# A change to a kernel

A Trainium2 kernel in raw Bass. Each change is traced through the code before it is run; then its result is given, and at the end why.

## The inputs

From the reference program:

~~~python
kernel_name = 'mk_adaln_ffn_d1_seqx_r2_4e7306'
~~~

The reference program's inputs, by name, type and shape:

~~~text
x: float32 [16, 512, 1024]
cond_1024: float32 [16, 512]
L0_cond_W3: float32 [512, 1024]
L0_cond_b3: float32 [1024]
L0_cond_W2: float32 [1024, 1024]
L0_cond_b2: float32 [1024]
L0_ffn_W_base: float32 [1024, 1024]
L0_ffn_b_base: float32 [1024]
L0_ffn_A_s: float32 [1024, 16]
L0_ffn_B_s: float32 [16, 1024]
L0_ffn_A_r: float32 [6, 1024, 16]
L0_ffn_B_r: float32 [6, 16, 1024]
L0_ffn_W_router: float32 [1024, 6]
L0_ffn_b_router: float32 [6]
~~~

## The kernel

This version passes the check below. Parts that the changes do not touch are left out, as marked.

~~~python
from contextlib import ExitStack
import concourse.bass as bass
from concourse import mybir
F32 = mybir.dt.float32
F32R = mybir.dt.float32r
ALU = mybir.AluOpType
ACT = mybir.ActivationFunctionType
AX = mybir.AxisListType
P = 128
NPROD = 7
H = 4
G11, G22, G12, G21 = range(4)
ONTO = (2, 3, 4, 6)
BATCH_OF = {G11: 0, G21: 0, G12: 1, G22: 1}
HALF_OF = {G11: 0, G21: 1, G12: 0, G22: 1}
C11, C12, C22, C21 = range(4)
GB, GA = range(2)
Q11, Q12, Q21, Q22 = range(4)
def adaln_ffn(nc, xT, condT, w3, w2, b2, wbase, bbase, acat, bcat, brouter, outT, E, R):
    NB, K, _, T = xT.shape
    NP = NB // 2
    D = K * P
    QK = w3.shape[1]
    AC = P
    assert E + (E + 1) * R <= AC
    TT = T // P
    HALF = K // 2
# ... lines 28 to 30 left out
    y_dram = nc.dram_tensor("y_scratch", (NB, K, P, T), F32, kind="Internal").ap()
    hw_dram = nc.dram_tensor("hw_scratch", (NB, AC, T), F32, kind="Internal").ap()
    logits_dram = nc.dram_tensor("logits_scratch", (NB, E, T), F32, kind="Internal").ap()
    gates_dram = nc.dram_tensor("gates_scratch", (NB, E, T), F32, kind="Internal").ap()
    with ExitStack() as ctx:
        def sb(name, shape, dt=F32, stack=ctx):
            return stack.enter_context(nc.sbuf_tensor(name, shape, dt))
        def sem(name):
            return ctx.enter_context(nc.semaphore(name))
        act_hi = sb("act_hi", [P, 2 * H, T], F32R)
        act_lo = sb("act_lo", [P, 2 * H, T], F32R)
        src = sb("src", [P, 4 * H, T])
# ... lines 43 to 45 left out
        buf3_lo = sb("buf3_lo", [P, H, T], F32R, rounded)
        rounded.close()
        buf1 = sb("buf1", [P, H, T])
        buf2 = sb("buf2", [P, H, T])
        buf3 = sb("buf3", [P, H, T])
        early = ExitStack()
        sb("early_pad0", [P, 3 * H, T], F32, early)
        w3_raw = sb("w3_raw", [P, 2, QK, D // 2], F32, early)
# ... lines 54 to 60 stand in the diff
        b3_sb = cond_b3[:, QK * NB:QK * NB + K]
        early.close()
        early = ExitStack()
        sb("early_pad2", [P, 4 * H, T], F32, early)
        s2 = sb("s2", [P, H, T], F32, early)
        sb("early_pad3", [P, (NPROD - 5) * H, T], F32, early)
        sb("early_pad4", [P, 4 * H, T], F32, early)
        s12 = sb("s12", [P, H, T], F32, early)
        r21 = sb("r21", [P, H, T], F32, early)
        r22 = sb("r22", [P, H, T], F32, early)
        early.close()
        early = ExitStack()
        wh_raw = sb("wh_raw", [P, NPROD, H, T], F32, early)
        wl_raw = sb("wl_raw", [P, NPROD, H, T], F32, early)
        early.close()
        w_hi = sb("w_hi", [P, NPROD, H, T], F32R)
        w_lo = sb("w_lo", [P, NPROD, H, T], F32R)
        stage1 = ExitStack()
        yhi = sb("yhi", [P, 2, T], F32R, stage1)
        a_hi = sb("a_hi", [P, K * AC], F32R, stage1)
        a_lo = sb("a_lo", [P, K * AC], F32R, stage1)
        h_sb = [sb("h_b", [AC, T], F32, stage1)]
        beats = sb("beats", [P, TT, E, E], F32, stage1)
# ... lines 84 to 96 stand in the diff
        earlier = sb("earlier", [P, E, E], F32, stage1)
        logits = sb("logits", [P, E, TT], F32, stage1)
        ex = sb("ex", [P, E, TT], F32, stage1)
        wtok = sb("wtok", [P, E, TT], F32, stage1)
        rank = sb("rank", [P, TT, E], F32, stage1)
        lmax = sb("lmax", [P, TT], F32, stage1)
        den = sb("den", [P, TT], F32, stage1)
        bb_sb = sb("bb_sb", [P, K], F32, stage1)
        stage1.close()
        stage1 = ExitStack()
        a_raw = sb("a_raw", [P, K * AC], F32, stage1)
        stage1.close()
        stage2 = ExitStack()
        sb("pad5", [P, D], F32, stage2)
        low_raw = sb("low_raw", [AC, D], F32, stage2)
# ... lines 112 to 114 left out
        stage2.close()
        low_hi = sb("low_hi", [AC, D], F32R)
        low_lo = sb("low_lo", [AC, D], F32R)
        ha_hi = sb("ha_hi", [AC, T], F32R)
        ha_lo = sb("ha_lo", [AC, T], F32R)
        hb_lo = sb("hb_lo", [AC, T], F32R)
        hb_hi = sb("hb_hi", [AC, T], F32R)
        hd = sb("hd", [AC, T])
# ... lines 123 to 138 stand in the diff
        w2_hi_done = sem("w2_hi_done")
        s4_hi_done = sem("s4_hi_done")
        s3_hi_done = sem("s3_hi_done")
        a22_hi_done = sem("a22_hi_done")
        w2_lo_done = sem("w2_lo_done")
        s2_hi_done = sem("s2_hi_done")
        s1_hi_done = sem("s1_hi_done")
        s1_made = sem("s1_made")
        s2_made = sem("s2_made")
        s4_made = sem("s4_made")
        s3_made = sem("s3_made")
# ... lines 150 to 158 stand in the diff
        t1_made = sem("t1_made")
        t2_made = sem("t2_made")
        t3_made = sem("t3_made")
        t4_made = sem("t4_made")
        hi_done = sem("hi_done")
        lo_done = sem("lo_done")
        op_used = sem("op_used")
        bank_done = sem("bank_done")
# ... lines 167 to 217 left out
        last_half_stored = sem("last_half_stored")
        def slot(g, n, k):
            return H * ((g + n) % 2) + k
        def op_no(g, n, k):
            return OPS * g + H * n + k + 1
        def used_no(g, n, k):
            return (H - 1) * (NPROD * g + n) + k + 1
        def group_no(g, n, j):
# ... lines 226 to 233 stand in the diff
            return 2 * i + w + 1
        def loads(g, q, n=0):
            if g < NP:
                return 16 * (g + 1)
            return 16 * (NP + {G11: 1, G21: 1, G12: 3, G22: 2}[q] * (g - NP) + n + 1)
        tile = lambda q, k: H * q + k
        STEPS = 10
        WB_ORDER = (0, 1, 3, 2, 4, 5, 6)
# ... lines 242 to 244 left out
        def _(sp):
            def load_x(i, q, k):
                sp.dma_start(src[:, tile(q, k), :], xT[2 * i + BATCH_OF[q], H * HALF_OF[q] + k]
                             ).then_inc(x_loaded[tile(q, k)], 16)
            def load_y(p, q, k):
                if q == G11:
# ... lines 251 to 257 left out
                sp.dma_start(src[:, tile(q, k), :], y_dram[2 * p + BATCH_OF[q], H * HALF_OF[q] + k]
                             ).then_inc(x_loaded[tile(q, k)], 16)
            def load_next(i, q, k):
                if i < LAST:
                    load_x(i + 1, q, k)
                else:
                    load_y(0, q, k)
            def load_w3(h, k):
                sp.dma_start(w3_raw[:, h, k], w3[h, k]).then_inc(w3_loaded[h * QK + k], 16)
            def load_w2(q, raw, k):
                sp.dma_start(raw[:, k, :], w2[q // 2, H * (q % 2) + k]).then_inc(w2_loaded[H * min(q, Q21) + k], 16)
            def load_quadrant(out, q, done):
                first = K * (q // 2) + H * (q % 2)
                sp.dma_start(out, wbase[first:first + H].rearrange("k p w -> p k w")).then_inc(done, 16)
            def store_logits(i, w):
                sp.wait_ge(h_copied, gate_no(i, w))
                sp.dma_start(logits_dram[2 * i + (w == GB)], h_sb[w][0:E, :]).then_inc(logits_stored, 16)
# ... lines 275 to 285 left out
            def load_grow(i, w):
# ... lines 287 to 289 left out
                    sp.wait_ge(hw_ready, n - 1)
                else:
                    sp.wait_ge(grow_set, 2)
                for e in range(E):
                    sp.dma_start(grow[E + e * R:E + (e + 1) * R, :],
                                 gates_dram[2 * i + (w == GB), e].partition_broadcast(R)).then_inc(grow_loaded, 16)
            def store_hw(i, w):
                sp.wait_ge(hw_ready, gate_no(i, w))
# ... lines 298 to 309 stand in the diff
            for k in range(H):
                load_x(0, G12, k)
            for k in range(H):
                load_x(0, G22, k)
            for k in range(H):
                load_w2(Q21, r21, k)
                load_w2(Q22, r22, k)
            sp.dma_start(b2_sb[:], b2).then_inc(bias_loaded, 16)
# ... lines 318 to 323 left out
            def pair(i):
# ... lines 325 to 328 left out
                if last:
                    sp.wait_ge(bank_done, group_no(i, 0, H - 1))
                    load_quadrant(wl_raw[:, 0], Q11, wl_loaded[0])
# ... lines 332 to 360 left out
                for k in range(H):
                    sp.wait_ge(lo_done, op_no(i, 5, k))
                    load_next(i, G11, k)
# ... lines 364 to 370 left out
                if last:
                    sp.wait_ge(wb_s1, H)
                    load_quadrant(wh_raw[:, 2], Q11, wh_loaded[2])
                    load_quadrant(wl_raw[:, 4], Q12, wl_loaded[4])
                for k in range(H):
                    sp.wait_ge(lo_done, op_no(i, 6, k))
                    load_next(i, G21, k)
# ... lines 378 to 385 left out
                sp.dma_start(y_dram[2 * i + 1, K - 1], buf3[:, H - 1, :]).then_inc(buf3_stored[H - 1], 16)
                if i == 0:
                    load_next(0, G12, H - 1)
                if last:
                    sp.wait_ge(bank_done, group_no(i, 5, H - 1))
                    load_quadrant(wl_raw[:, 5], Q11, wl_loaded[5])
# ... lines 392 to 417 left out
            def pair2(p):
# ... lines 419 to 434 left out
                for k in range(H):
                    sp.wait_ge(lo_done, op_no(g, 3, k))
                    sp.dma_start(src[:, tile(G12, k), :], xT[2 * p, k]).then_inc(x_loaded[tile(G12, k)], 16)
# ... lines 438 to 443 left out
                for k in range(H):
                    sp.wait_ge(lo_done, op_no(g, 4, k))
                    sp.dma_start(src[:, tile(G22, k), :], xT[2 * p, H + k]).then_inc(x_loaded[tile(G22, k)], 16)
                for j in range(H):
                    sp.wait_ge(c11_out, four(p, j))
                    sp.dma_start(outT[2 * p, j], buf1[:, j, :]).then_inc(buf1_stored[j], 16)
                    sp.dma_start(src[:, tile(G12, j), :], xT[2 * p + 1, H + j]).then_inc(x_loaded[tile(G12, j)], 16)
                for j in range(H):
                    sp.wait_ge(buf1_stored[j], 16 * (2 * g + 1))
                    sp.dma_start(buf1[:, j, :], xT[2 * p + 1, j]).then_inc(x12_loaded[j], 16)
                if p == 0:
                    store_gates(LAST, GA)
                if more:
                    for k in range(H):
                        sp.wait_ge(lo_done, op_no(g, 5, k))
                        load_y(p + 1, G11, k)
# ... lines 460 to 467 left out
                if more:
# ... lines 469 to 471 left out
                    for k in range(H):
                        sp.wait_ge(lo_done, op_no(g, 6, k))
                        load_y(p + 1, G21, k)
# ... lines 475 to 483 left out
                pair2(p)
            sp.wait_ge(c21_done, four(ALL - 1, H - 1))
            sp.dma_start(outT[2 * LAST, K - 1, :, 0:T // 2], buf2[:, H - 1, 0:T // 2]).then_inc(buf2_stored[H - 1], 16)
            sp.wait_ge(last_half_stored, 16)
            for j in range(H):
                sp.wait_ge(buf1_stored[j], 16 * 2 * ALL)
                sp.wait_ge(buf2_stored[j], 16 * ALL)
# ... lines 491 to 504 stand in the diff
                for k in ks:
# ... lines 506 to 512 stand in the diff
            def shift2_of(i, ks=range(H)):
                k = ks[-1]
                pool.wait_ge(shift_made[G22], four(i, k))
                pool.wait_ge(shift_made[G12], four(i, k))
                nc.gpsimd.tensor_tensor(shift2[:, ks[0]:k + 1], shift[:, H * G22 + ks[0]:H * G22 + k + 1],
                                        shift[:, H * G12 + ks[0]:H * G12 + k + 1], ALU.subtract
                                        ).then_inc(shift2_made, len(ks))
            def w2_high(n, raw, k):
                nc.gpsimd.tensor_copy(w_hi[:, n, k, :], raw[:, k, :]).then_inc(w2_hi_done, 1)
            for k in range(H):
                pool.wait_ge(w2_loaded[H * Q12 + k], 16)
                w2_high(1, r12, k)
            for k in range(H):
                shift_of(0, G21, (k,))
# ... lines 527 to 531 left out
            for i in range(1, NP):
                shift_of(i, G22)
                shift_of(i, G11)
                shift_of(i, G12)
                shift2_of(i)
                shift_of(i, G21)
        @block.scalar
        def _(act):
            def x_scale(i, q, k):
                t = tile(q, k)
# ... lines 542 to 547 stand in the diff
            def free(g, n, k):
                if k < H - 1:
                    act.wait_ge(op_used, used_no(g, n, k) - 2 * (H - 1))
                else:
                    act.wait_ge(bank_done, group_no(g, n, H - 1) - 2 * H)
            def high(g, n, k, first=False):
                func, source, shifted = ACT.Copy, src, False
                if n == 2:
                    source, t = buf3, k
                else:
                    q = {0: G11, 1: G21, 3: G12, 4: G22, 5: G11, 6: G21}[n]
# ... lines 559 to 570 left out
                else:
                    act.wait_ge(x_loaded[t], loads(g, q))
                    func = ACT.Copy if n == 0 else ACT.Relu
                if not first:
                    free(g, n, k)
                if shifted:
                    nc.scalar.activation(act_hi[:, slot(g, n, k), :], source[:, t, :], ACT.Identity,
                                         bias=shift[:, t:t + 1]).then_inc(hi_done, 1)
                else:
                    nc.scalar.activation(act_hi[:, slot(g, n, k), :], source[:, t, :], func).then_inc(hi_done, 1)
            def y_high(i, c, j):
                func = ACT.Copy
# ... lines 583 to 598 left out
            def copy_p0(g, j):
# ... lines 600 to 604 left out
                nc.scalar.activation(buf1[:, j, :], ps[:, j, :], ACT.Copy).then_inc(p0_copied, 1)
            def copy_u2(g, j):
# ... lines 607 to 611 left out
                nc.scalar.activation(buf2[:, j, :], ps[:, j, :], ACT.Copy).then_inc(u2_copied, 1)
            def copy_u4(g, j):
                act.wait_ge(bank_done, group_no(g, 3, j))
                if g == 0:
                    nc.scalar.activation(src[:, tile(G12, j), :], ps[:, j, :], ACT.Copy).then_inc(u4_copied, 1)
# ... lines 617 to 620 left out
                nc.scalar.activation(buf3[:, j, :], ps[:, j, :], ACT.Copy).then_inc(u4_copied, 1)
# ... lines 622 to 624 left out
            def c12(i, j):
# ... lines 626 to 628 left out
                nc.scalar.activation(buf1[:, j, :], ps[:, j, :], ACT.Relu, bias=b2_sb[:, j:j + 1]
                                     ).then_inc(c12_done, 1)
            def copy_h(i, w):
                act.wait_ge(y_used, y_no(i, C22 if w == GB else C21, H - 1))
                if i > 0:
                    act.wait_ge(hw_stored[w], 16 * i)
                nc.scalar.activation(h_sb[w][:], ps[0:AC, H_BANK[w], :], ACT.Copy).then_inc(h_copied, 1)
            def exponent(i, w):
# ... lines 637 to 675 stand in the diff
            high(0, 1, H - 1, True)
            for k in range(H):
                x_scale(0, G22, k)
            for j in range(H):
                copy_p0(0, j)
            def sum_high(n, raw, k):
                act.wait_ge(s2_made if n == 2 else s1_made, k + 1)
                nc.scalar.activation(w_hi[:, n, k, :], raw[:, k, :], ACT.Copy
# ... lines 684 to 691 left out
            nc.scalar.activation(a_hi[:], a_raw[:], ACT.Copy).then_inc(a_hi_made, 1)
            act.wait_ge(bias_loaded, 16 * 3)
            def wb_high(n, k):
# ... lines 695 to 705 left out
                nc.scalar.activation(w_hi[:, n, k, :], wl_raw[:, 2 if n == 3 else n, k, :], ACT.Copy
                                     ).then_inc(wb_hi_done, 1)
            def s3_high(k):
                act.wait_ge(s3_made, k + 1)
                nc.scalar.activation(w_hi[:, 5, k, :], r21[:, k, :], ACT.Copy).then_inc(s3_hi_done, 1)
            def pair(i):
# ... lines 712 to 722 left out
                if i == 0:
# ... lines 724 to 727 left out
                    for k in range(H):
                        act.wait_ge(s4_made, k + 1)
                        act.wait_ge(w2_lo_done, 2 * H + k + 1)
                        nc.scalar.activation(w_hi[:, 4, k, :], r12[:, k, :], ACT.Copy).then_inc(s4_hi_done, 1)
# ... lines 732 to 752 left out
                    for k in range(H):
                        act.wait_ge(w2_lo_done, 4 * H + k + 1)
                        nc.scalar.activation(w_hi[:, 6, k, :], r22[:, k, :], ACT.Copy).then_inc(a22_hi_done, 1)
# ... lines 756 to 758 left out
                    for k in range(H):
                        x_scale(1, G22, k)
                    y_high(0, C12, 3)
                    y_high(0, C22, 0)
                    for k in range(H):
                        x_scale(1, G11, k)
# ... lines 765 to 771 left out
                    for k in range(H):
                        x_scale(1, G21, k)
                else:
# ... lines 775 to 801 left out
                    for j in range(H):
# ... lines 803 to 807 left out
                        if not last:
                            x_scale(i + 1, G22, j)
# ... lines 810 to 812 left out
                    for j in range(H):
# ... lines 814 to 816 left out
                        if not last:
                            x_scale(i + 1, G11, j)
# ... lines 819 to 821 left out
                    for j in range(H):
# ... lines 823 to 825 left out
                        if not last:
                            x_scale(i + 1, G21, j)
# ... lines 828 to 831 left out
            def lr_high_a(p):
# ... lines 833 to 835 left out
                nc.scalar.activation(ha_hi[:], ha_raw[:], ACT.Copy).then_inc(lr_hi_done, 1)
            def lr_high_b(p):
# ... lines 838 to 842 left out
                nc.scalar.activation(hb_hi[:], hb_raw[:], ACT.Copy).then_inc(lr_hi_done, 1)
            def lr_high_d(p):
                act.wait_ge(hd_made, p + 1)
                act.wait_ge(lr_done, four(p, H - 1))
                nc.scalar.activation(ha_hi[:], hd[:], ACT.Copy).then_inc(lr_hi_done, 1)
            def pair2(p):
# ... lines 849 to 866 left out
                if p == 0:
                    exponent(LAST, GB)
                    act.wait_ge(low_loaded, 16)
                    nc.scalar.activation(low_hi[:], low_raw[:], ACT.Copy).then_inc(low_hi_done, 1)
# ... lines 871 to 896 left out
                        lr_high_d(p)
                if p < LAST:
                    for j in range(H):
                        high(g + 1, 0, j)
            for p in range(NP):
                pair2(p)
            act.wait_ge(c21_done, four(ALL - 1, H - 1) + 1)
            act.dma_start(outT[2 * LAST, K - 1, :, T // 2:T], buf2[:, H - 1, T // 2:T]).then_inc(last_half_stored, 16)
# ... lines 905 to 918 stand in the diff
                                        ALU.subtract).then_inc(w2_lo_done, 1)
            def w2_low(n, raw, ks=range(H)):
                for k in ks:
                    if n == 4:
                        dve.wait_ge(s4_hi_done, k + 1)
                    elif n == 5:
                        dve.wait_ge(s3_hi_done, k + 1)
                    elif n == 6:
# ... lines 927 to 933 left out
            def low(g, n, k):
                s = slot(g, n, k)
                if n == 2:
                    source = buf3[:, k, :]
                else:
                    t = tile({0: G11, 1: G21, 3: G12, 4: G22, 5: G11, 6: G21}[n], k)
                    source = src[:, t, :]
                dve.wait_ge(hi_done, op_no(g, n, k))
                if g < NP and n in (0, 1, 3, 4):
                    nc.vector.scalar_tensor_tensor(act_lo[:, s, :], source, shift[:, t:t + 1],
                                                   act_hi[:, s, :].bitcast(F32), ALU.add,
                                                   ALU.subtract).then_inc(lo_done, 1)
                elif g >= NP and n in (1, 4):
                    nc.vector.scalar_tensor_tensor(act_lo[:, s, :], source, 0.0, act_hi[:, s, :].bitcast(F32),
                                                   ALU.max, ALU.subtract).then_inc(lo_done, 1)
                else:
                    nc.vector.tensor_tensor(act_lo[:, s, :], source, act_hi[:, s, :].bitcast(F32),
                                            ALU.subtract).then_inc(lo_done, 1)
            def t1(g, k):
# ... lines 953 to 960 stand in the diff
                else:
                    dve.wait_ge(x_loaded[t], loads(g, G12))
                    dve.wait_ge(x_loaded[a], loads(g, G11))
                    nc.vector.tensor_tensor(src[:, t, :], src[:, t, :], src[:, a, :], ALU.subtract
                                            ).then_inc(t1_made, 1)
            def t2(g, k):
                dve.wait_ge(t1_made, four(g, k))
# ... lines 968 to 971 left out
                if g < NP:
                    dve.wait_ge(shift2_made, four(g, k))
                    nc.vector.scalar_tensor_tensor(buf3[:, k, :], src[:, tile(G22, k), :], shift2[:, k:k + 1],
                                                   src[:, tile(G12, k), :], ALU.add, ALU.subtract
                                                   ).then_inc(t2_made, 1)
                else:
                    dve.wait_ge(x_loaded[tile(G22, k)], loads(g, G22))
                    nc.vector.scalar_tensor_tensor(buf3[:, k, :], src[:, tile(G22, k), :], 0.0,
                                                   src[:, tile(G12, k), :], ALU.max, ALU.subtract).then_inc(t2_made, 1)
            def t3(g, k):
                t = tile(G11, k)
                dve.wait_ge(t2_made, four(g, k))
                if g < NP:
                    nc.vector.scalar_tensor_tensor(src[:, t, :], buf3[:, k, :], shift[:, t:t + 1], src[:, t, :],
                                                   ALU.subtract, ALU.subtract).then_inc(t3_made, 1)
                else:
                    nc.vector.tensor_tensor(src[:, t, :], buf3[:, k, :], src[:, t, :], ALU.subtract
                                            ).then_inc(t3_made, 1)
            def t4(g, k):
                dve.wait_ge(lo_done, op_no(g, 1, k))
                if g < NP:
                    t = tile(G21, k)
                    nc.vector.scalar_tensor_tensor(src[:, t, :], src[:, t, :], shift[:, t:t + 1], buf3[:, k, :],
                                                   ALU.add, ALU.subtract).then_inc(t4_made, 1)
                else:
                    nc.vector.scalar_tensor_tensor(src[:, tile(G21, k), :], src[:, tile(G21, k), :], 0.0,
                                                   buf3[:, k, :], ALU.max, ALU.subtract).then_inc(t4_made, 1)
            def add_bank(bank, bias, buf, done):
                nc.vector.scalar_tensor_tensor(buf, ps[:, bank, :], bias, buf, ALU.add, ALU.add).then_inc(done, 1)
            def c11(g, j):
                dve.wait_ge(p0_copied, four(g, j))
                dve.wait_ge(bank_done, group_no(g, 1, j))
                bias = b2_sb if g < NP else bb_sb
                add_bank(Z_BANK + (j % 2 if g > 0 else j), bias[:, j:j + 1], buf1[:, j, :], c11_done)
            def c22(g, j):
                dve.wait_ge(u4_copied, four(g, j))
                dve.wait_ge(bank_done, group_no(g, 5, j))
                bias = b2_sb if g < NP else bb_sb
                if g == 0:
                    dve.wait_ge(t4_made, j + 1)
                    nc.vector.scalar_tensor_tensor(buf3[:, j, :], ps[:, j, :], bias[:, H + j:H + j + 1],
                                                   src[:, tile(G12, j), :], ALU.add, ALU.add).then_inc(c22_done, 1)
                else:
                    add_bank(j, bias[:, H + j:H + j + 1], buf3[:, j, :], c22_done)
            def c21(g, j):
                dve.wait_ge(u2_copied, four(g, j))
                dve.wait_ge(bank_done, group_no(g, 6, j))
                bias = b2_sb if g < NP else bb_sb
                add_bank(j, bias[:, H + j:H + j + 1], buf2[:, j, :], c21_done)
# ... lines 1021 to 1038 left out
            over_experts = [P, TT, E]
            pairs = [P, TT, E, E]
            by_token = lambda v: v[:].rearrange("p e t -> p t e")
            def gate_logits(i, w):
# ... lines 1043 to 1045 left out
                nc.vector.tensor_tensor(tok, tok, br_sb[:, :].unsqueeze(1).to_broadcast(over_experts),
                                        ALU.add).then_inc(gate_step, 1)
# ... lines 1048 to 1052 left out
            def gate_weights(i, w):
# ... lines 1054 to 1063 left out
                then_next(nc.vector.tensor_tensor(gates, gates, den[:, :].unsqueeze(2).to_broadcast(over_experts),
                                                  ALU.mult))
# ... lines 1066 to 1069 left out
                then_next(nc.vector.tensor_tensor(
                    ties[:], ties[:], earlier[:, :, :].unsqueeze(1).to_broadcast(pairs), ALU.mult))
                then_next(nc.vector.tensor_tensor(beats[:], beats[:], ties[:], ALU.add))
                then_next(nc.vector.reduce_sum(rank[:], beats[:], axis=AX.X))
                if n > 1:
                    dve.wait_ge(gates_stored, 16 * (n - 1))
                nc.vector.scalar_tensor_tensor(by_token(wtok), rank[:], 1.5, gates, ALU.is_lt, ALU.mult
                                               ).then_inc(gates_ready, 1)
                assert step[0] == STEPS
            def gate_apply(i, w):
                n = gate_no(i, w)
                h = h_sb[w]
# ... lines 1082 to 1111 stand in the diff
                    low(0, 1, k - 1)
            t1(0, 0)
            low(0, 1, H - 1)
            for k in range(1, H):
                t1(0, k)
            def sums(k):
                dve.wait_ge(w2_loaded[H * Q21 + k], 32)
                nc.vector.tensor_tensor(s12[:, k, :], r21[:, k, :], r22[:, k, :], ALU.add).then_inc(s1_made, 1)
                dve.wait_ge(s1_made, k + 1)
                nc.vector.tensor_tensor(s2[:, k, :], s12[:, k, :], r11[:, k, :], ALU.subtract).then_inc(s2_made, 1)
            sums(0)
            for k in range(H):
                t2(0, k)
                if k + 1 < H:
                    sums(k + 1)
# ... lines 1127 to 1133 stand in the diff
                    low(0, 3, k)
                c11(0, 0)
                c11(0, 1)
                for k in range(H):
                    dve.wait_ge(s2_made, k + 1)
                    dve.wait_ge(w2_lo_done, H + k + 1)
                    nc.vector.tensor_tensor(r12[:, k, :], r12[:, k, :], s2[:, k, :], ALU.subtract).then_inc(s4_made, 1)
                for k in range(H):
                    w2_low(4, r12, (k,))
                    low(0, 4, k)
# ... lines 1144 to 1150 left out
                for k in range(H):
                    nc.vector.tensor_tensor(r21[:, k, :], r11[:, k, :], r21[:, k, :], ALU.subtract).then_inc(s3_made, 1)
# ... lines 1153 to 1158 left out
                for j in range(H):
                    low(0, 5, j)
# ... lines 1161 to 1168 left out
                low(0, 6, 0)
                low(0, 6, 1)
                y_low(0, C12, 2)
                low(0, 6, 2)
                low(0, 6, 3)
# ... lines 1174 to 1180 left out
            def wb_sum_1(k):
                dve.wait_ge(wl_loaded[2], 16)
                dve.wait_ge(wh_loaded[2], 16)
                nc.vector.tensor_tensor(wl_raw[:, 2, k, :], wl_raw[:, 2, k, :], wh_raw[:, 2, k, :],
                                        ALU.add).then_inc(wb_s1, 1)
# ... lines 1186 to 1200 left out
            def pair(i):
                if i == 0:
                    first_pair()
                else:
                    c21(i - 1, H - 1)
                    y_low(i - 1, C21, 0)
                    for j in range(H):
                        low(i, 1, j)
# ... lines 1209 to 1211 left out
                    for j in range(H):
                        low(i, 2, j)
# ... lines 1214 to 1219 left out
                    for j in range(H):
                        low(i, 3, j)
# ... lines 1222 to 1225 left out
                    for j in range(H):
                        low(i, 4, j)
# ... lines 1228 to 1236 left out
                    for j in range(H):
                        low(i, 5, j)
# ... lines 1239 to 1247 left out
                    for j in range(H):
                        low(i, 6, j)
# ... lines 1250 to 1261 left out
                if i == 0:
                    c21(0, 0)
                    y_low(0, C22, 1)
                    low(1, 0, 0)
                    t1(1, 0)
                    low(1, 0, 1)
                    y_low(0, C22, 2)
                    c21(0, 1)
                    low(1, 0, 2)
                    y_low(0, C22, 3)
                    low(1, 0, 3)
# ... lines 1273 to 1275 left out
                else:
                    for j in range(H):
                        low(i + 1, 0, j)
# ... lines 1279 to 1307 left out
            def c11_add_low(p, j):
                dve.wait_ge(c11_done, four(NP + p, j))
                dve.wait_ge(lr_done, four(p, j))
                nc.vector.tensor_tensor(buf1[:, j, :], ps[:, Z_BANK + j % 2, :], buf1[:, j, :],
                                        ALU.add).then_inc(c11_low, 1)
            def c11_add_x(p, j):
                dve.wait_ge(c11_low, four(p, j))
                dve.wait_ge(x_loaded[tile(G12, j)], loads(NP + p, G12, 1))
                nc.vector.tensor_tensor(buf1[:, j, :], src[:, tile(G12, j), :], buf1[:, j, :],
                                        ALU.add).then_inc(c11_out, 1)
# ... lines 1318 to 1321 left out
            def u4_add_x(p, j):
                dve.wait_ge(u4_copied, four(NP + p, j))
                dve.wait_ge(x_loaded[tile(G12, j)], loads(NP + p, G12, 2))
                nc.vector.tensor_tensor(buf3[:, j, :], src[:, tile(G12, j), :], buf3[:, j, :],
                                        ALU.add).then_inc(x22_added, 1)
            def u2_add_x(p, j):
                dve.wait_ge(u2_copied, four(NP + p, j))
                dve.wait_ge(x_loaded[tile(G22, j)], loads(NP + p, G22, 1))
                nc.vector.tensor_tensor(buf2[:, j, :], src[:, tile(G22, j), :], buf2[:, j, :],
                                        ALU.add).then_inc(x21_added, 1)
            def pair2(p):
# ... lines 1333 to 1336 left out
                for j in range(H):
                    low(g, 1, j)
# ... lines 1339 to 1341 left out
                for j in range(H):
                    low(g, 2, j)
# ... lines 1344 to 1358 left out
                for j in range(H):
                    low(g, 3, j)
# ... lines 1361 to 1369 left out
                for j in range(H):
                    low(g, 4, j)
# ... lines 1372 to 1379 left out
                if p == 0:
                    for k in range(H):
                        wb_sum_3(k)
                    for j in range(H):
                        low(g, 5, j)
                        wb_low(5, j)
                for j in range(H):
                    if p > 0:
                        low(g, 5, j)
# ... lines 1389 to 1396 left out
                for j in range(H):
                    low(g, 6, j)
# ... lines 1399 to 1410 left out
                for j in range(H):
                    if p < LAST:
                        low(g + 1, 0, j)
# ... lines 1414 to 1420 left out
            for h in range(2):
                part = slice(h * T // 2, (h + 1) * T // 2)
                nc.vector.scalar_tensor_tensor(buf2[:, H - 1, part], ps[:, H - 1, part], bb_sb[:, K - 1:K],
                                               buf2[:, H - 1, part], ALU.add, ALU.add).then_inc(c21_done, 1)
        @block.tensor
        def _(pe):
            def three(out, wh, wl, a_h, a_l, start, stop, onto=False):
                nc.tensor.matmul(out, wh, a_h, start=start, stop=False, skip_group_check=onto)
                nc.tensor.matmul(out, wh, a_l, start=False, stop=False, skip_group_check=onto)
                return nc.tensor.matmul(out, wl, a_h, start=False, stop=stop, skip_group_check=onto)
# ... lines 1431 to 1458 stand in the diff
                        pe.wait_ge(c21_done, four(g - 1, j))
                elif n == 1:
                    if g == 0:
                        pe.wait_ge(q_ready, 2)
                    elif j >= 2:
                        pe.wait_ge(c11_done, four(g, j - 2))
                    elif g == 1:
                        pe.wait_ge(c11_done, H)
# ... lines 1467 to 1480 left out
            def group(g, n, j, low_rank=None):
                bank_free(g, n, j)
                bank = j if n != 1 else Z_BANK + j % 2
                cols = slice(j * P, (j + 1) * P)
                for k in range(H):
# ... lines 1486 to 1491 left out
                    s = slot(g, n, k)
                    mm = three(ps[:, bank, :], w_hi[:, n, k, cols], w_lo[:, n, k, cols], act_hi[:, s, :],
                               act_lo[:, s, :], k == 0 and n not in ONTO, k == H - 1 and low_rank is None, n in ONTO)
                    if j == H - 1 and k < H - 1:
                        mm.then_inc(op_used, 1)
                if low_rank is not None:
# ... lines 1498 to 1500 left out
                    cols = slice((H * f + j) * P, (H * f + j + 1) * P)
                    mm = three(ps[:, bank, :], low_hi[:, cols], low_lo[:, cols], hi[:, :], lo[:, :], False, True,
                               n in ONTO)
                mm.then_inc(bank_done, 1)
            def first_groups(n):
                onto = n in ONTO
                for k in range(H):
                    pe.wait_ge(lo_done, op_no(0, n, k))
                    pe.wait_ge(w2_lo_done, H * n + k + 1)
                    for j in range(H):
                        if k == 0:
                            bank_free(0, n, j)
                        cols = slice(j * P, (j + 1) * P)
                        mm = three(ps[:, Z_BANK + j if n == 1 else j, :], w_hi[:, n, k, cols], w_lo[:, n, k, cols],
                                   act_hi[:, slot(0, n, k), :], act_lo[:, slot(0, n, k), :], k == 0 and not onto,
                                   k == H - 1, onto)
                        if k == H - 1:
# ... lines 1518 to 1525 stand in the diff
                if f == 0:
                    if i > 0:
                        pe.wait_ge(h_copied, gate_no(i - 1, w))
                    else:
                        pe.wait_ge(c11_done, H_BANK[w] - Z_BANK + 1)
                pe.wait_ge(ylo_done, y_no(i, c, j))
                buf = {C11: buf1_lo, C12: buf1_lo, C22: buf3_lo, C21: buf2_lo}[c]
                s = (y_no(i, c, j) - 1) % 2
                cols = slice(f * AC, (f + 1) * AC)
                three(ps[0:AC, H_BANK[w], :], a_hi[:, cols], a_lo[:, cols], yhi[:, s, :], buf[:, j, :],
                      f == 0, f == K - 1).then_inc(y_used, 1)
# ... lines 1537 to 1562 left out
            def low_rank_c11(p, j):
# ... lines 1564 to 1571 left out
                cols = slice(j * P, (j + 1) * P)
                three(ps[:, Z_BANK + j % 2, :], low_hi[:, cols], low_lo[:, cols], ha_hi[:, :], ha_lo[:, :],
# ... lines 1574 to 1595 left out
def kernel(x, cond_1024, L0_cond_W3, L0_cond_b3, L0_cond_W2, L0_cond_b2, L0_ffn_W_base, L0_ffn_b_base, L0_ffn_A_s,
# ... lines 1597 to 1601 left out
    x, cond, w3, b3, w2, b2, wbase, bbase, a_s, b_s, a_r, b_r, w_router, b_router = (
# ... lines 1603 to 1613 left out
    arrays = {
        "xT": x.transpose(0, 2, 1).reshape(nb, k, P, t),
        "condT": np.concatenate([cond.T.reshape(q // P, P, nb).transpose(1, 0, 2).reshape(P, -1), columns(b3)], axis=1),
        "w3": w3.reshape(q // P, P, 2, d // 2).transpose(2, 0, 1, 3),
        "w2": w2.reshape(k, P, 2, d // 2).transpose(2, 0, 1, 3),
# ... lines 1619 to 1633 left out
~~~

## The check

Each version is built for the chip and then run in the instruction-level simulator with its race detector on. The run must end, and the outputs must be finite and agree with the reference within bounds. A version can fail by a data race, a semaphore race, a deadlock, NaN or inf, wrong values, a read of memory that it has not written, or a refusal by the build. The simulator fills memory that was never written with NaN and refuses most reads of bytes that still belong to an earlier tile.

## Change 1, to the kernel above

~~~diff
--- before.py
+++ after.py
@@ -54,7 +54,6 @@
         r11 = sb("r11", [P, H, T], F32, early)
         r12 = sb("r12", [P, H, T], F32, early)
         sb("early_pad1", [P, 3 * H, T], F32, early)
-        qrow = sb("qrow", [NB, D], F32, early)
         zeros = sb("zeros", [P, T], mybir.dt.bfloat16, early)
         cond_b3 = sb("cond_b3", [P, QK * NB + K], F32, early)
         cond_sb = cond_b3[:, 0:QK * NB].rearrange("p (k b) -> p k b", b=NB)
@@ -84,13 +83,11 @@
         ties = sb("ties", [P, TT, E, E], F32, stage1)
         sb("pad7", [P, T - 2 * TT * E * E], F32, stage1)
         b2_sb = sb("b2_sb", [P, K], F32, stage1)
-        q1 = sb("q1", [P, K, NB], F32, stage1)
         qn = sb("qn", [P, K, NB], F32, stage1)
         vsum = sb("vsum", [P, 4 * H], F32, stage1)
         shift = sb("shift", [P, 4 * H], F32, stage1)
         shift2 = sb("shift2", [P, H], F32, stage1)
-        ident = sb("ident", [P, P], F32, stage1)
-        sb("pad8", [P, T - K - 2 * K * NB - 9 * H - P], F32, stage1)
+        sb("pad8", [P, T - K - K * NB - 9 * H], F32, stage1)
         h_sb.append(sb("h_a", [AC, T], F32, stage1))
         grow = sb("grow", [AC, T], F32, stage1)
         br_sb = sb("br_sb", [P, E], F32, stage1)
@@ -123,16 +120,14 @@
         ps = ctx.enter_context(nc.psum_tensor("ps", [P, 8, T], F32))
         Z_BANK = 4
         H_BANK = {GA: 6, GB: 7}
-        Q_BANK, QT_BANK, WARM_BANK = 4, 6, 0
-        q_tok = [ps[:, QT_BANK + h, 0:HALF * NB].rearrange("p (m b) -> p m b", b=NB) for h in range(2)]
+        WARM_BANK = HALF
+        q_banks = [ps[:, h * HALF:(h + 1) * HALF, 0:NB] for h in range(2)]
         warm_set = sem("warm_set")
         cond_loaded = sem("cond_loaded")
         bias_loaded = sem("bias_loaded")
         w3_loaded = [sem(f"w3_loaded{n}") for n in range(2 * QK)]
         w2_loaded = [sem(f"w2_loaded{n}") for n in range(3 * H)]
         q_sum = sem("q_sum")
-        q_copied = sem("q_copied")
-        q_turned = sem("q_turned")
         q_biased = sem("q_biased")
         q_ready = sem("q_ready")
         first_hi_done = sem("first_hi_done")
@@ -150,9 +145,9 @@
         const_step = sem("const_step")
         grow_set = sem("grow_set")
         x_loaded = [sem(f"x_loaded{t}") for t in range(4 * H)]
-        first_sum = sem("first_sum")
+        first_x_rest = sem("first_x_rest")
+        first_w2_rest = sem("first_w2_rest")
         first_mean = sem("first_mean")
-        first_x1 = sem("first_x1")
         x_scaled = {q: sem(f"x_scaled{q}") for q in (G11, G22, G21)}
         shift_made = [sem(f"shift_made{q}") for q in ("a1", "b2", "t1", "a2")]
         shift2_made = sem("shift2_made")
@@ -226,8 +221,8 @@
             return OPS * g + H * n + j + 1
         def four(g, j):
             return H * g + j + 1
-        def scaled_no(i, q, k):
-            return H * (i - (q == G11)) + k + 1
+        def scaled_no(i, k):
+            return H * i + k + 1
         def y_no(i, c, j):
             return 4 * H * i + H * c + j + 1
         def gate_no(i, w):
@@ -298,12 +293,17 @@
                 sp.dma_start(hw_dram[2 * i + (w == GB)], h_sb[w][:]).then_inc(hw_stored[w], 16)
             load_w3(0, 0)
             load_w3(0, 2)
+            sp.dma_start(src[0:P // 2, tile(G11, 0), :], xT[0, 0, 0:P // 2]).then_inc(x_loaded[tile(G11, 0)], 16)
+            sp.dma_start(r11[0:P // 2, 0, :], w2[0, 0, 0:P // 2]).then_inc(w2_loaded[H * Q11], 16)
             load_w3(1, 0)
-            load_x(0, G11, 0)
+            load_w2(Q11, r11, 1)
+            load_x(0, G11, 2)
             load_w3(1, 2)
-            for k in range(1, H):
-                load_x(0, G11, k)
+            load_w3(1, 3)
+            for k in range(2, H):
                 load_w2(Q11, r11, k)
+                if k + 1 < H:
+                    load_x(0, G11, k + 1)
             for k in range(H):
                 load_x(0, G21, k)
                 load_w2(Q12, r12, k)
@@ -491,14 +491,11 @@
                 sp.wait_ge(buf3_stored[j], 16 * ALL)
         @block.gpsimd
         def _(pool):
-            nc.gpsimd.memset(ident[:], 0.0).then_inc(const_step, 1)
             nc.gpsimd.memset(earlier[:], 0.0).then_inc(const_step, 1)
             nc.gpsimd.memset(grow[:], 1.0).then_inc(grow_set, 1)
             pool.wait_ge(grow_set, 1)
             nc.gpsimd.memset(grow[0:E, :], 0.0).then_inc(grow_set, 1)
-            pool.wait_ge(const_step, 2)
-            nc.gpsimd.affine_select(out=ident[:], in_=ident[:], compare_op=ALU.not_equal, fill=1.0, base=0,
-                                    pattern=[[-1, P]], channel_multiplier=1).then_inc(const_step, 1)
+            pool.wait_ge(const_step, 1)
             for e in range(1, E):
                 nc.gpsimd.memset(earlier[:, e, 0:e], 1.0).then_inc(const_step, 1)
             def shift_of(i, q, ks=range(H)):
@@ -506,7 +503,7 @@
                     if q == G12:
                         pool.wait_ge(t1_made, four(i, k))
                     else:
-                        pool.wait_ge(x_scaled[q], scaled_no(i, q, k))
+                        pool.wait_ge(x_scaled[q], scaled_no(i, k))
                 at = slice(H * q + ks[0], H * q + ks[0] + len(ks))
                 nc.gpsimd.tensor_scalar(shift[:, at], vsum[:, at], 1.0 / T, None,
                                         ALU.mult).then_inc(shift_made[q], len(ks))
@@ -542,6 +539,8 @@
                 act.wait_ge(x_loaded[t], 16 * (i + 1))
                 if i == 0:
                     act.wait_ge(q_ready, 1 + HALF_OF[q])
+                    if t == tile(G11, 0):
+                        act.wait_ge(first_x_rest, 16)
                 nc.scalar.activation(src[:, t, :], src[:, t, :], ACT.Identity,
                                      scale=qn[:, H * HALF_OF[q] + k, 2 * i + BATCH_OF[q]:2 * i + BATCH_OF[q] + 1],
                                      accum_out=vsum[:, t:t + 1]).then_inc(x_scaled[q], 1)
@@ -637,39 +636,26 @@
                 act.wait_ge(shift_ready, gate_no(i, w))
                 nc.scalar.activation(ex[:], logits[:], ACT.Exp).then_inc(exp_done, 1)
             def first_hi(k):
-                act.wait_ge(first_x1, k + 1)
                 act.wait_ge(first_mean, k + 1)
                 nc.scalar.activation(act_hi[:, slot(0, 0, k), :], src[:, tile(G11, k), :], ACT.Identity,
                                      bias=shift[:, tile(G11, k):tile(G11, k) + 1]).then_inc(hi_done, 1)
             def first_w2(k):
                 act.wait_ge(w2_loaded[H * Q11 + k], 16)
+                if k == 0:
+                    act.wait_ge(first_w2_rest, 16)
                 nc.scalar.activation(w_hi[:, 0, k, :], r11[:, k, :], ACT.Copy).then_inc(first_hi_done, 1)
-            def first_total(k):
-                t = tile(G11, k)
-                act.wait_ge(x_loaded[t], 16)
-                nc.scalar.activation(act_lo[:, slot(0, 1, k), :], src[:, t, :], ACT.Copy,
-                                     accum_out=vsum[:, t:t + 1]).then_inc(first_sum, 1)
             act.dma_start(cond_b3[:], condT).then_inc(cond_loaded, 16)
             act.dma_start(w3_raw[:, 0, 1], w3[0, 1]).then_inc(w3_loaded[1], 16)
             act.dma_start(w3_raw[:, 0, 3], w3[0, 3]).then_inc(w3_loaded[3], 16)
+            act.dma_start(src[P // 2:P, tile(G11, 0), :], xT[0, 0, P // 2:P]).then_inc(first_x_rest, 16)
+            act.dma_start(r11[P // 2:P, 0, :], w2[0, 0, P // 2:P]).then_inc(first_w2_rest, 16)
+            act.dma_start(src[:, tile(G11, 1), :], xT[0, 1]).then_inc(x_loaded[tile(G11, 1)], 16)
             act.dma_start(w3_raw[:, 1, 1], w3[1, 1]).then_inc(w3_loaded[QK + 1], 16)
-            act.dma_start(r11[:, 0, :], w2[0, 0]).then_inc(w2_loaded[H * Q11], 16)
-            act.dma_start(w3_raw[:, 1, 3], w3[1, 3]).then_inc(w3_loaded[QK + 3], 16)
-            first_total(0)
-            first_w2(0)
-            first_hi(0)
-            first_total(1)
-            first_w2(1)
-            act.wait_ge(q_sum, 2)
-            nc.scalar.activation(qrow[:, D // 2:D], ps[0:NB, Q_BANK + 1, :], ACT.Copy).then_inc(q_copied, 1)
-            first_total(2)
-            first_hi(1)
-            first_w2(2)
-            first_total(3)
-            first_hi(2)
-            first_w2(3)
+            for k in range(H):
+                x_scale(0, G11, k)
+                first_w2(k)
+                first_hi(k)
             x_scale(0, G21, 0)
-            first_hi(3)
             for k in range(1, H):
                 x_scale(0, G21, k)
                 high(0, 1, k - 1, True)
@@ -905,14 +891,12 @@
         @block.vector
         def _(dve):
             def condition(h):
-                part = q1[:, h * HALF:(h + 1) * HALF, :]
-                scaled = qn[:, h * HALF:(h + 1) * HALF, :]
+                part = qn[:, h * HALF:(h + 1) * HALF, :]
                 bias = b3_sb[:, h * HALF:(h + 1) * HALF].unsqueeze(2).to_broadcast([P, HALF, NB])
-                dve.wait_ge(q_turned, h + 1)
-                nc.vector.tensor_tensor(part, q_tok[h], bias, ALU.add).then_inc(q_biased, 1)
-                dve.wait_ge(q_biased, 2 * h + 1)
-                nc.vector.tensor_scalar(scaled, part, 0.0, float(T), ALU.max, ALU.mult).then_inc(q_biased, 1)
-                nc.vector.tensor_scalar(part, part, 0.0, None, ALU.max).then_inc(q_ready, 1)
+                dve.wait_ge(q_sum, h + 1)
+                nc.vector.tensor_tensor(part, q_banks[h], bias, ALU.add).then_inc(q_biased, 1)
+                dve.wait_ge(q_biased, h + 1)
+                nc.vector.tensor_scalar(part, part, 0.0, float(T), ALU.max, ALU.mult).then_inc(q_ready, 1)
             def first_w2_low(k):
                 dve.wait_ge(first_hi_done, k + 1)
                 nc.vector.tensor_tensor(w_lo[:, 0, k, :], r11[:, k, :], w_hi[:, 0, k, :].bitcast(F32),
@@ -953,8 +937,7 @@
                 t, a = tile(G12, k), tile(G11, k)
                 if g < NP:
                     dve.wait_ge(x_loaded[t], 16 * (g + 1))
-                    if g > 0:
-                        dve.wait_ge(x_scaled[G11], scaled_no(g, G11, k))
+                    dve.wait_ge(x_scaled[G11], scaled_no(g, k))
                     nc.vector.scalar_tensor_tensor(src[:, t, :], src[:, t, :], qn[:, k, 2 * g + 1:2 * g + 2],
                                                    src[:, a, :], ALU.mult, ALU.subtract,
                                                    accum_out=vsum[:, t:t + 1]).then_inc(t1_made, 1)
@@ -1082,30 +1065,18 @@
                 dve.wait_ge(grow_loaded, 16 * E * n)
                 nc.vector.tensor_tensor(h[:], h[:], grow[:], ALU.mult).then_inc(hw_ready, 1)
             nc.vector.memset(zeros[:], 0.0).then_inc(warm_set, 1)
-            dve.wait_ge(q_sum, 1)
-            nc.vector.tensor_copy(qrow[:, 0:D // 2], ps[0:NB, Q_BANK, :]).then_inc(q_copied, 1)
             dve.wait_ge(cond_loaded, 16)
             condition(0)
-            def first_scale(k):
+            def first_shift(k):
                 t = tile(G11, k)
-                dve.wait_ge(x_loaded[t], 16)
-                dve.wait_ge(q_ready, 1)
-                dve.wait_ge(first_sum, k + 1)
-                nc.vector.tensor_scalar(src[:, t, :], src[:, t, :], qn[:, k, 0:1], None,
-                                        ALU.mult).then_inc(first_x1, 1)
-                nc.vector.tensor_tensor(shift[:, t:t + 1], vsum[:, t:t + 1], q1[:, k, 0:1],
+                dve.wait_ge(x_scaled[G11], scaled_no(0, k))
+                nc.vector.tensor_scalar(shift[:, t:t + 1], vsum[:, t:t + 1], 1.0 / T, None,
                                         ALU.mult).then_inc(first_mean, 1)
-            first_scale(0)
-            first_w2_low(0)
-            low(0, 0, 0)
-            first_scale(1)
-            for k in range(1, H):
+            for k in range(H):
+                first_shift(k)
                 first_w2_low(k)
-                if k < H - 1:
-                    first_scale(k + 1)
-                if k == 2:
-                    condition(1)
                 low(0, 0, k)
+            condition(1)
             for k in range(H):
                 w2_low(1, r12, (k,))
                 if k > 0:
@@ -1127,7 +1098,7 @@
                 w2_low(2, s2, (k,))
                 low(0, 2, k)
             dve.wait_ge(bias_loaded, 16 * 3)
-            dve.wait_ge(const_step, 2 + E)
+            dve.wait_ge(const_step, E)
             def first_pair():
                 for k in range(H):
                     w2_low(3, s12, (k,))
@@ -1431,28 +1402,21 @@
             def project(h, ks):
                 for k in ks:
                     pe.wait_ge(w3_loaded[h * QK + k], 16)
-                    mm = nc.tensor.matmul(ps[0:NB, Q_BANK + h, :], cond_sb[:, k, :], w3_raw[:, h, k, :],
-                                          start=(k == 0), stop=(k == QK - 1))
+                    for m in range(HALF):
+                        mm = nc.tensor.matmul(ps[:, h * HALF + m, 0:NB],
+                                              w3_raw[:, h, k, m * P:(m + 1) * P], cond_sb[:, k, :],
+                                              start=(k == 0), stop=(k == QK - 1))
                 if k == QK - 1:
                     mm.then_inc(q_sum, 1)
-            def turn(h):
-                pe.wait_ge(q_copied, h + 1)
-                for m in range(HALF):
-                    cols = slice((h * HALF + m) * P, (h * HALF + m + 1) * P)
-                    tr = nc.tensor.transpose(q_tok[h][:, m, :], qrow[:, cols], ident[0:NB, 0:NB])
-                tr.then_inc(q_turned, 1)
             def warm(count):
                 for _ in range(count):
                     nc.tensor.matmul(ps[:, WARM_BANK, :], zeros[:, 0:P], zeros[:], start=True, stop=True)
             pe.wait_ge(warm_set, 1)
-            warm(6)
+            warm(7)
             pe.wait_ge(cond_loaded, 16)
             project(0, range(QK))
+            warm(6)
             project(1, (0,))
-            pe.wait_ge(const_step, 3)
-            turn(0)
-            project(1, range(1, QK))
-            warm(1)
             def bank_free(g, n, j):
                 if n == 0:
                     if g > 0:
@@ -1518,8 +1482,8 @@
                             mm.then_inc(bank_done, 1)
                     if k < H - 1:
                         mm.then_inc(op_used, 1)
-                    if k == 0 and n == 0:
-                        turn(1)
+                    if n == 0 and k < 2:
+                        project(1, ((1,), (2, 3))[k])
             def project_y(i, c, j):
                 w = GA if c in (C11, C21) else GB
                 f = j if c in (C11, C12) else H + j
~~~

### Trace

1. Hunks in order.
 - SBUF early: `qrow` removed, so `zeros` and `cond_b3` move down.
 - SBUF stage1: `q1` and `ident` removed, `pad8` resized.
 - PSUM names: `WARM_BANK = HALF`, `q_banks` replaces `q_tok`.
 - Semaphores: `q_copied`, `q_turned`, `first_sum`, `first_x1` go; `first_x_rest`, `first_w2_rest` come.
 - `scaled_no` loses its `q` argument.
 - SP: first loads reordered, two tiles halved.
 - Pool: `ident` work removed, `const_step` counts reduced.
 - ACT: `x_scale` gets an extra wait; `first_total` and the `qrow` copy go; one loop replaces the opening.
 - DVE: `condition` rewritten in place on `qn`; `first_shift` replaces `first_scale`; `t1` waits for every g; `const_step` target is E.
 - PE: `project` produces the transposed result in 4 banks per half; `turn` goes; warm counts change; `first_groups(0)` carries the rest of half 1.

2. Sizes. H = 4, K = 8, HALF = 4. `load_w2` fills `raw[:, k, :]` of width T from D // 2 columns, so T = D // 2 = 512. The w3 loads name k = 0..3, so QK = 4. One unit below is T fp32 = 2 KiB.

3. Early region, in units from the start of the region: pad0 0-12, `w3_raw` 12-20, `r11` 20-24, `r12` 24-28, pad1 28-40. Before, `qrow` sat at 40-42 and `zeros` at 42. Now `zeros` is at 40-40.5 and `cond_b3` just after. Over the same bytes lie `w_hi` 0-28 and `w_lo` 28-56, so `w_lo[:, 3, 0]` is 40-41. `s12` starts at 44, `r21` at 48. Does anything write 40-41 while `zeros` or `cond_b3` is still needed? The writer is `w2_low(3, s12, (k,))` in `first_pair`, on DVE. It stands after `condition(1)`, which waits `q_sum` 2. That increment is on the last projection matmul, later on PE than every warm matmul, and the Trainium skill's TensorE page says matmuls start and complete in program order. `b3_sb` is read by `condition` itself, earlier on DVE and followed by the `q_ready` chain. Closed. `s2` at 16-20 covers half 1 of `w3_raw`; `sums(0)` also comes after `condition(1)`, so its reads are over.

4. Stage1 block. Old sum: K + 2·K·NB + 9H + P + (T − K − 2·K·NB − 9H − P) = T. New: K + K·NB + 9H + (T − K − K·NB − 9H) = T. `h_a` and everything after keep their place; the moved tensors stay in the same 2 KiB. The overlays from the later stage therefore cover the same set of tensors.

5. Projection shapes. `w3_raw[:, h, k, m*P:(m+1)*P]` is stationary [128,128], `cond_sb[:, k, :]` moving [128, NB], out `ps[:, h*HALF+m, 0:NB]` [128, NB]: row p is channel h·512 + m·128 + p. `q_banks[h]` is [P, 4, NB], `bias` is [P, HALF, NB] from columns h·4..h·4+3, and `qn[:, h*4:(h+1)*4, :]` matches. All fp32. The `tensor_tensor` has one PSUM input and one SBUF input, which is legal. The removed transpose is no longer needed because the output already has channels on partitions.

6. Banks and accumulation. `warm(7)` on bank 4; `project(0)` on banks 0-3 with start at k = 0 and stop at k = 3; `warm(6)` on bank 4; `project(1, (0,))` on banks 4-7 with start. Does a later start clear the open sums of half 1? `first_groups(0)` uses banks j = 0..3, each start clearing only its own bank, and no printed warm call follows. At k = 0 comes `project(1,(1,))`, at k = 1 `project(1,(2,3))`; start is false there and stop falls on k = 3. Each group has its own bank, so the sums survive.

7. Overwriting before reading. `bank_free(0, 0, j)` shows no wait when g = 0. May PE write banks 0-3 while `condition(0)` reads them? PE waits `lo_done` 1, which follows `hi_done` 1, then `first_mean` 1, then `x_scaled[G11]` 1, then `q_ready` 1, and the read precedes that through `q_biased` 1. Ordered. Banks 4-7: n = 1 waits `pe.wait_ge(q_ready, 2)`, after `condition(1)`. While `condition(0)` reads banks 0-3, PE is on 4-7; while `condition(1)` reads 4-7, PE can be only on 0-3. No collision.

8. `condition` semaphores. Wait `q_sum` h+1; add increments `q_biased` to h+1; wait h+1; the in-place `tensor_scalar` then increments `q_ready` to h+1. One increment each per call. The same-engine read after write has its semaphore. `qn` = T·max(q, 0), as before.

9. Cycles at the opening. ACT for k = 0: `x_scale` needs `q_ready` 1; `first_w2(0)` needs loads; `first_hi(0)` needs `first_mean` 1. DVE: `condition(0)`, then `first_shift(0)` on `x_scaled` 1, `first_w2_low(0)` on `first_hi_done` 1, `low(0,0,0)` on `hi_done` 1. k = 3 runs alike with 4. Then `condition(1)` needs `q_sum` 2, which PE gives after its k = 1 trip (`lo_done` 2, `w2_lo_done` 2); both are already past. ACT's `x_scale(0, G21, 0)` needs `q_ready` 2 and only follows the loop. Nothing in the loop needs half 1. PE's k = 2 trip needs `lo_done` 3, which comes before `condition(1)` on DVE. No cycle.

10. Values of `shift`. Old: sum(x)·max(q,0). New: accumulated T·q·x times 1/T, the same quantity. `vsum` comes from ACT under `x_scaled`, which DVE waits on. `low` reads `shift` after `hi_done`, which itself lies after `first_mean`.

11. Loads. x G11: tile 0 in halves on SP and ACT, tile 1 on ACT, tile 2 on SP, tile 3 in the k = 2 trip (k + 1 < 4). `r11`: 0 in halves, 1, then 2 and 3 in the loop. w3 half 0: 0, 2 on SP and 1, 3 on ACT; half 1: 0, 2, 3 on SP and 1 on ACT. All eight present, none twice. Is a half of tile 0 read too soon? `x_scale` tests `t == tile(G11, 0)` = 0 and waits `first_x_rest`; `first_w2(0)` waits `first_w2_rest`. Later DVE reads of `r11` (in `sums`) follow `first_w2_low(0)`, which waited `first_hi_done`. The next load into tile 0 or 1 waits `lo_done` `op_no(0, 5, k)`, past the first wait on `x_loaded`, so 16 and 32 cannot be confused.

12. `scaled_no`. ACT now also counts pair 0 for G11: 1-4 in pair 0, 5-8 in pair 1, so H·i + k + 1 is right. `shift_of` and `t1` use the two-argument form. For g = 0, `t1` waits k + 1 instead of relying on DVE's own scaling. Lines left out cannot be searched for other uses.

13. `const_step`. One memset of `earlier` gives 1, Pool waits 1, then E − 1 memsets make E. DVE waits E. PE's wait on 3 went with `turn`. `grow_set` is untouched.

14. Removed scratch. `first_total` wrote `act_lo` slots 4-7 only as a dump; `low(0,1,k)` writes them before PE reads. `t1` reads `qn[:, k, 1:2]` with k < 4, from `condition(0)`; G21 and G22 use columns 4-7 and wait `q_ready` 2.

15. Weighing. No fault was found on the printed lines. The riskiest access is PE's write of banks 0-3 in `first_groups(0)` with no direct bank wait; `pe.wait_ge(lo_done, op_no(0, n, k))` closes it through the `q_ready` chain. Next is `zeros` and `cond_b3` under `w_lo[:, 3, 0]`, closed by `dve.wait_ge(q_sum, h + 1)`. The forecast is a pass; the remaining doubt lies in the left-out lines.

Verdict before the run: it passes the check (chance of passing: 88 in 100).

### Result

The version passed the check. It also gave the right result on a Trainium2 chip.

## Why change 1 passed

A near version failed with a data race:

~~~text
PsumBankConflict: PSUM bank conflict (core 0): DVE READ(ps) and the earlier PE WRITE(ps) both use PSUM bank 4, partitions 0-31, and nothing orders them: the earlier instruction is PE instruction #28 and engine DVE is only synchronized with PE instructions through #23.
Prior Instruction I-9031 :  PE Matmult wait:S[w3_loaded4]>=16 out=[dt.float32@ps_set+2064:[[4096, 128], [1, 16]]] in=[dt.float32@cond_b3_set:[[72, 128], [1, 16]], dt.float32@w3_raw_set+2048:[[4096, 128], [1, 128]]] start_tensor_calc=True stop_tensor_calc=False tile_size=(128, 128) tile_position=(0, 0) 
[cut]
~~~

From that version to this one:

~~~diff
--- before.py
+++ after.py
@@ -121,6 +121,6 @@
         Z_BANK = 4
         H_BANK = {GA: 6, GB: 7}
-        Q_BANK, WARM_BANK = 4, 0
-        q_banks = [ps[:, Q_BANK:Q_BANK + HALF, h * NB:(h + 1) * NB] for h in range(2)]
+        WARM_BANK = HALF
+        q_banks = [ps[:, h * HALF:(h + 1) * HALF, 0:NB] for h in range(2)]
         warm_set = sem("warm_set")
         cond_loaded = sem("cond_loaded")
@@ -655,7 +655,6 @@
                 x_scale(0, G11, k)
                 first_w2(k)
-                if k == H - 1:
-                    x_scale(0, G21, 0)
                 first_hi(k)
+            x_scale(0, G21, 0)
             for k in range(1, H):
                 x_scale(0, G21, k)
@@ -1405,5 +1404,5 @@
                     pe.wait_ge(w3_loaded[h * QK + k], 16)
                     for m in range(HALF):
-                        mm = nc.tensor.matmul(ps[:, Q_BANK + m, h * NB:(h + 1) * NB],
+                        mm = nc.tensor.matmul(ps[:, h * HALF + m, 0:NB],
                                               w3_raw[:, h, k, m * P:(m + 1) * P], cond_sb[:, k, :],
                                               start=(k == 0), stop=(k == QK - 1))
@@ -1417,7 +1416,6 @@
             pe.wait_ge(cond_loaded, 16)
             project(0, range(QK))
-            warm(4)
+            warm(6)
             project(1, (0,))
-            warm(2)
             def bank_free(g, n, j):
                 if n == 0:
~~~

The easiest place to break is PSUM during the opening projections. `condition(h)` reads `q_banks[h]` on DVE after only `dve.wait_ge(q_sum, h + 1)`, while PE goes on to `warm(6)` and `project(1, (0,))`. Here `q_banks = [ps[:, h * HALF:(h + 1) * HALF, 0:NB] for h in range(2)]` and `ps[:, h * HALF + m, 0:NB]` put half 0 in banks 0 to 3 and half 1 in banks 4 to 7, and `WARM_BANK = HALF` keeps the warm matmuls in bank 4. So DVE reads banks 0 to 3 while PE writes only 4 to 7.

The near version kept both halves in banks 4 to 7, at different columns: `ps[:, Q_BANK + m, h * NB:(h + 1) * NB]`. Its message names a PE write to bank 4 that waits `w3_loaded4`, which is half 1, k = 0, at element offset 2064 (4·512 + 16, so bank 4, column NB = 16). The DVE read is `condition(0)`, synchronized only through PE #23: `warm(7)` and the 16 matmuls of `project(0, range(QK))` make 23, and after `warm(4)` the first matmul of `project(1, (0,))` is #28.

The rule is in the message and the Trainium skill's PSUM page: two engines on one bank and quadrant need an order, disjoint columns included.

The later reuse is ordered: banks 0 to 3 by `pe.wait_ge(lo_done, op_no(0, n, k))`, banks 4 to 7 by `pe.wait_ge(q_ready, 2)`.

The trace in hindsight. The forecast was right. Steps 6 and 7 decided it: the bank lists for each half, then "While `condition(0)` reads banks 0-3, PE is on 4-7", which is exactly what the near version lacked. The waits in step 7 and the chain in step 9 recount correctly. Step 7 read `bank_free(0, 0, j)` from its `n == 0` branch, which is printed whole (`if g > 0:` and the `c21_done` wait), though lines 1467 to 1480 are left out; step 12 could not search the left-out lines for other uses of `scaled_no`. The pass settles both doubts for the simulator; the chip run gave the right result on its own.

To carry over. When a projection is split into halves so that one half is read from PSUM while TensorE computes the other, check that the halves lie in different banks, since disjoint columns of one bank still conflict, and find the wait that orders each later reuse of those banks.
